# A change to a kernel

A Trainium2 kernel in raw Bass. Each change is traced through the code before it is run; then its result is given, and at the end why.

## The inputs

From the reference program:

~~~python
kernel_name = 'mk_gnn_ffn_d4_gnn_r32_06ce2b'
~~~

The reference program's inputs, by name, type and shape:

~~~text
x: float32 [3125, 256]
src: int32 [50000]
dst: int32 [50000]
edge_attr_50: float32 [50000, 50]
edge_type_8: int32 [50000]
edge_weight: float32 [50000]
node_vec: float32 [3125]
L0_gnn_weight: float32 [8, 8192]
L0_ffn_gate_w: float32 [256, 16]
L0_ffn_gate_b: float32 [16]
L0_ffn_w1: float32 [16, 256, 512]
L0_ffn_b1: float32 [16, 512]
L0_ffn_w2: float32 [16, 512, 256]
L0_ffn_b2: float32 [16, 256]
L0_ffn_gamma: float32 [256]
L0_ffn_beta: float32 [256]
L1_gnn_gat_w: float32 [256, 256]
L1_gnn_gat_a_src: float32 [4, 64]
L1_gnn_gat_a_tgt: float32 [4, 64]
L1_gnn_gat_b: float32 [256]
L1_gnn_ln_local_g: float32 [256]
L1_gnn_ln_local_b: float32 [256]
L1_gnn_ln_global_g: float32 [256]
L1_gnn_ln_global_b: float32 [256]
L1_gnn_ln2_g: float32 [256]
L1_gnn_ln2_b: float32 [256]
L1_gnn_in_proj_w: float32 [512, 256]
L1_gnn_conv_w: float32 [256, 4]
L1_gnn_conv_b: float32 [256]
L1_gnn_x_proj_w: float32 [48, 256]
L1_gnn_dt_proj_w: float32 [256, 16]
L1_gnn_dt_proj_b: float32 [256]
L1_gnn_A_log: float32 [256, 16]
L1_gnn_D_param: float32 [256]
L1_gnn_out_proj_w: float32 [256, 256]
L1_gnn_wl: float32 [256, 256]
L1_gnn_wg: float32 [256, 256]
L1_gnn_ff1_w: float32 [512, 256]
L1_gnn_ff1_b: float32 [512]
L1_gnn_ff2_w: float32 [256, 512]
L1_gnn_ff2_b: float32 [256]
L1_ffn_W_gat: float32 [256, 16]
L1_ffn_att_src: float32 [4, 4]
L1_ffn_att_dst: float32 [4, 4]
L1_ffn_b_gat: float32 [16]
L1_ffn_ln_gamma: float32 [16]
L1_ffn_ln_beta: float32 [16]
L1_ffn_W1: float32 [4, 256, 512]
L1_ffn_b1: float32 [4, 512]
L1_ffn_W2: float32 [4, 512, 256]
L1_ffn_b2: float32 [4, 256]
L1_ffn_edge_index: int32 [2, 32768]
L2_gnn_W: float32 [8, 256, 32]
L2_gnn_a: float32 [8, 64]
L2_ffn_gate_w: float32 [256, 8]
L2_ffn_gate_b: float32 [8]
L2_ffn_w1: float32 [8, 256, 1024]
L2_ffn_b1: float32 [8, 1024]
L2_ffn_w2: float32 [8, 1024, 256]
L2_ffn_b2: float32 [8, 256]
L3_gnn_mlp_w1: float32 [50, 256]
L3_gnn_mlp_b1: float32 [256]
L3_gnn_mlp_w2: float32 [256, 256]
L3_gnn_mlp_b2: float32 [256]
L3_gnn_lin1_w: float32 [256, 256]
L3_gnn_lin2_w: float32 [256, 256]
L3_gnn_lin2_b: float32 [256]
L3_gnn_lin_w: float32 [256, 256]
L3_gnn_lin_b: float32 [256]
L3_ffn_router_w1: float32 [256, 128]
L3_ffn_router_b1: float32 [128]
L3_ffn_router_w2: float32 [128, 6]
L3_ffn_router_b2: float32 [6]
L3_ffn_expert_w1: float32 [6, 256, 256]
L3_ffn_expert_b1: float32 [6, 256]
L3_ffn_expert_w2: float32 [6, 256, 256]
L3_ffn_expert_b2: float32 [6, 256]
L3_ffn_expert_w3: float32 [6, 256, 256]
L3_ffn_expert_b3: float32 [6, 256]
~~~

## The kernel

This version passes the check below. Parts that the changes do not touch are left out, as marked.

~~~python
import math
from contextlib import ExitStack
import numpy as np
import concourse.bass as bass
from concourse import mybir
ALU = mybir.AluOpType
ACT = mybir.ActivationFunctionType
AX_X = mybir.AxisListType.X
F32 = mybir.dt.float32
I32 = mybir.dt.int32
BF16 = mybir.dt.bfloat16
RMAX = bass.bass_isa.ReduceOp.max
ds = bass.ds
N, D, E = 3125, 256, 50000
P = 125
# ... lines 16 to 44 left out
    def sb(self, name, shape, dt=F32):
        self.k.uid += 1
        return self.ctx.enter_context(self.nc.sbuf_tensor(f"{name}_{self.k.uid}", shape, dt))
    def ps(self, name, shape, dt=F32):
        self.k.uid += 1
        return self.ctx.enter_context(self.nc.psum_tensor(f"{name}_{self.k.uid}", shape, dt))
# ... lines 51 to 68 left out
def split_index(nc, c, node, tile_of, lo, whole, size=P):
# ... lines 70 to 79 left out
        made, loaded = s.sem("made"), s.sem("loaded")
# ... lines 81 to 99 left out
KC = ECP // 4
def sort_edges(k, cols, edge, edge_w, small, fld, slot_i):
    nc = k.nc
    with stage(k) as s:
        dst_f, t_of, lo, whole = (s.sb(n, [128, ECP]) for n in ("dst_f", "t_of", "lo", "whole"))
# ... lines 105 to 107 left out
        tri, before, ones = s.sb("tri", [128, 128], BF16), s.sb("before", [KC, 4, EC], BF16), s.sb("ones_b", [128, 128], BF16)
        tot, wide = s.sb("tot", [KC, NT, 4], BF16), s.sb("wide", [KC, 3, 4, 128], BF16)
        cnt, part, nb, end, base, one = (s.sb(n, [128, NT]) for n in ("cnt", "part", "nb", "end", "base", "one"))
# ... lines 111 to 117 left out
        ps, ps_pos, ps_s = s.ps("ps", [P, 4, 512]), s.ps("ps_pos", [128, 2, 512]), s.ps("ps_s", [128, 512])
# ... lines 119 to 281 left out
        ps = s.ps("turned", [128, 4, 512])
# ... lines 283 to 315 left out
def make_records(k, fld, slot_i, attr_t, m_w1, m_b1, m_w2, m_b2, noise):
# ... lines 317 to 319 left out
    with stage(k) as s:
        attr = s.sb("attr", [K1, R, GE])
        hid, hs = s.sb("hid", [128, 2, 2, GE]), s.sb("hs", [128, 2, 2, GE])
# ... lines 323 to 325 left out
        w2, b2 = s.sb("w2", [128, 2, D]), s.sb("b2", [128, D])
        ps_h, ps_f = s.ps("ps_h", [128, 2, 2, 512]), s.ps("ps_f", [128, 2, G, D])
# ... lines 328 to 428 left out
        self.n_in, self.attr, self.w1, self.b1, self.w2, self.b2 = n_in, attr, w1, b1, w2, b2
# ... lines 430 to 439 left out
        ps = s.ps("ps", [P, G, 512])
# ... lines 441 to 458 left out
            both = s.sb("both", [128, G, H2])
# ... lines 460 to 671 left out
def attention_and_inputs(k, table, idx, acc, heads, vt, xn_d, cols, u, w_in, conv_w, conv_b, x_proj, dt_w, dt_b):
# ... lines 673 to 688 left out
    with stage(k) as s:
# ... lines 690 to 692 left out
        both = s.sb("both", [128, G, H2])
# ... lines 694 to 698 left out
        ps, ps_b, ps_v, weight = s.ps("ps", [P, 3, 512]), s.ps("ps_b", [128, G * 128]), s.ps("ps_v", [128, 512]), s.ps("weight", [128, G, heads])
# ... lines 700 to 704 left out
        loaded, made, in_mm, in_read, chain, convd, acted, exps, squared, used, summed = (
            s.sem(n) for n in ("loaded", "made", "in_mm", "in_read", "chain", "convd", "acted", "exps", "squared", "used", "summed"))
# ... lines 707 to 977 left out
def first_of_max(nc, dve, c, score, best, onehot, ramp, tmp, pick):
    L = score.shape[-1]
    wide = lambda a: a.unsqueeze(2).to_broadcast([P, NT, L])
# ... lines 981 to 985 left out
def gates(k, cols, gate, n_exp, w, bias, mode, router=None, scores=None, choice=None, also=()):
    nc = k.nc
    L = n_exp
    with stage(k) as s:
# ... lines 990 to 992 left out
        m1, m2, pick, w1, w2 = (s.sb(n, [P, NT]) for n in ("m1", "m2", "pick", "w1", "w2"))
        w_sb, b_sb = s.sb("w", [128, 2, L]), s.sb("b", [P, L])
        ps = s.ps("ps", [P, 512])
# ... lines 996 to 1001 left out
        with s.block() as block:
# ... lines 1003 to 1058 left out
            def _(dve):
                c = Chain(dve, chain)
                wide = lambda a: a.unsqueeze(2).to_broadcast([P, NT, L])
# ... lines 1062 to 1101 left out
def front(k, rows, cols, tokens_d, n_exp, w, bias, mode, choice, router=None, also=(), kept=()):
    nc = k.nc
    L = n_exp
    STEP = 5
    GROUPS = NT // STEP
    with stage(k) as s:
        sb3 = lambda n: s.sb(n, [P, NT, L])
        lg, tmp, oh1, oh2, rest, ramp = (sb3(n) for n in ("lg", "tmp", "oh1", "oh2", "rest", "ramp"))
        m1, m2, pick, w1, w2 = (s.sb(n, [P, NT]) for n in ("m1", "m2", "pick", "w1", "w2"))
# ... lines 1111 to 1113 left out
        ps_t, ps = s.ps("ps_t", [128, 4, 512]), s.ps("ps", [P, 512])
# ... lines 1115 to 1123 left out
        span = lambda g: slice(g * STEP, (g + 1) * STEP)
        with s.block() as block:
# ... lines 1126 to 1218 left out
            def _(dve):
                c = Chain(dve, chain)
                wide = lambda a: a.unsqueeze(2).to_broadcast([P, NT, L])
                def measure(g):
                    for t in range(g * STEP, (g + 1) * STEP):
                        c.step(nc.vector.bn_stats(stats[:, t, :], k.x[:, t, :]))
                    c.wait()
                    for t in range(g * STEP, (g + 1) * STEP):
                        c.step(nc.vector.bn_aggr(mv[:, t, :], stats[:, t, :]))
                    c.wait()
                    nc.vector.tensor_scalar(veps[:, span(g)], mv[:, span(g), 1], EPS, None, ALU.add).then_inc(var, 1)
# ... lines 1230 to 1274 left out
def route(k, choice, slot_i, block_i, token_i, to_i, n_exp, chosen, blocks, cut, capacity=None, loads=()):
    nc = k.nc
    L = n_exp
    LN, BR = cut.lanes, cut.rows
# ... lines 1279 to 1281 left out
    with stage(k) as s:
# ... lines 1283 to 1285 left out
        earlier = s.sb("earlier", [P, L, NT])
# ... lines 1287 to 1301 left out
        made, chain, summed, mm, marked, found, halved, places = (s.sem(n) for n in ("made", "chain", "summed", "mm", "marked", "found", "halved", "places"))
# ... lines 1303 to 1410 left out
def fetch_pairs(k, table, wt, rows, norm=None, out=None, sort=False):
    nc = k.nc
    STEP, R = 5, 4
    GROUPS = NT // STEP
    answers = table.rearrange("(q t p) f -> p q t f", q=2, p=P)
    with stage(k) as s:
# ... lines 1417 to 1419 left out
        span = lambda g: slice(g * STEP, (g + 1) * STEP)
        base = rows if norm else k.x
# ... lines 1422 to 1426 left out
            g_sb = s.sb("gamma", [P, D])
            g_in, var, sd, shifted, normed = (s.sem(n) for n in ("g_in", "var", "sd", "shifted", "normed"))
        with s.block() as block:
# ... lines 1430 to 1463 left out
            def _(dve):
                c = Chain(dve, chain)
                def weigh(g):
                    for q in range(2):
                        n = 2 * g + q
                        dve.wait_ge(got_in[n % R], 32 * (n // R + 1))
                        for t in range(g * STEP, (g + 1) * STEP):
                            if q:
                                dve.wait_ge(used, 2 * STEP * g + t % STEP + 1)
                            nc.vector.scalar_tensor_tensor(base[:, t, :], got[:, n % R, t % STEP, :], wt[:, q, t:t + 1], base[:, t, :], ALU.mult, ALU.add).then_inc(used, 1)
                    dve.wait_ge(used, 2 * STEP * (g + 1))
                def measure(g):
                    for t in range(g * STEP, (g + 1) * STEP):
                        c.step(nc.vector.bn_stats(stats[:, t, :], rows[:, t, :]))
                    c.wait()
                    for t in range(g * STEP, (g + 1) * STEP):
                        c.step(nc.vector.bn_aggr(mv[:, t, :], stats[:, t, :]))
                    c.wait()
                    nc.vector.tensor_scalar(veps[:, span(g)], mv[:, span(g), 1], EPS, None, ALU.add).then_inc(var, 1)
                def shifts(g):
                    dve.wait_ge(sd, g + 1)
                    c.link(nc.vector.reciprocal(rstd[:, span(g)], veps[:, span(g)]))
                    nc.vector.scalar_tensor_tensor(shift[:, span(g)], mv[:, span(g), 0], -1.0, rstd[:, span(g)], ALU.mult, ALU.mult).then_inc(shifted, 1)
# ... lines 1487 to 1501 left out
def fetch_rows(k, table, slot_i, wt, chosen, rows, norm=None, clean=None, out=None):
    nc = k.nc
    RING, STEP = 10, 5
    GROUPS = NT // STEP
    BIG = 3.4028234e38
    with stage(k) as s:
# ... lines 1508 to 1510 left out
        span = lambda g: slice(g * STEP, (g + 1) * STEP)
# ... lines 1512 to 1514 left out
            g_sb, b_sb = s.sb("gamma", [P, D]), s.sb("beta", [P, D])
# ... lines 1516 to 1518 left out
        with s.block() as block:
# ... lines 1520 to 1527 left out
            def _(sp):
                if norm:
                    sp.dma_start(b_sb[:], norm[1].partition_broadcast(P)).then_inc(g_in, 16)
                    sp.dma_start(g_sb[:], norm[0].partition_broadcast(P)).then_inc(g_in, 16)
# ... lines 1532 to 1547 left out
            def _(dve):
# ... lines 1549 to 1563 left out
                def measure(g):
                    for t in range(g * STEP, (g + 1) * STEP):
                        c.step(nc.vector.bn_stats(stats[:, t, :], rows[:, t, :]))
                    c.wait()
                    for t in range(g * STEP, (g + 1) * STEP):
                        c.step(nc.vector.bn_aggr(mv[:, t, :], stats[:, t, :]))
                    c.wait()
                    nc.vector.tensor_scalar(veps[:, span(g)], mv[:, span(g), 1], EPS, None, ALU.add).then_inc(var, 1)
                def shifts(g):
                    dve.wait_ge(sd, g + 1)
                    c.link(nc.vector.reciprocal(rstd[:, span(g)], veps[:, span(g)]))
                    nc.vector.scalar_tensor_tensor(shift[:, span(g)], mv[:, span(g), 0], -1.0, rstd[:, span(g)], ALU.mult, ALU.mult).then_inc(shifted, 1)
                def add(g):
                    wide = lambda a: a[:].unsqueeze(1).to_broadcast([P, STEP, D])
# ... lines 1578 to 1624 left out
def block_experts(k, table, token_i, result, block_i, x, blocks, cut, sort=False, shift=None, to_i=None, held=None, ahead=None):
    nc = k.nc
    FC = x.f // 128
    FM = 2 if x.wm is not None else 0
    TB, LN, BR = cut.tiles, cut.lanes, cut.rows
# ... lines 1630 to 1645 left out
    with stage(k) as s:
# ... lines 1647 to 1650 left out
        hid = s.sb("hid", [128, 2, FC, BR])
# ... lines 1652 to 1654 left out
        ps_t, ps_h, ps_o = s.ps("ps_t", [128, 2, 512]), s.ps("ps_h", [128, 4, 512]), s.ps("ps_o", [LN, 2, 512])
# ... lines 1656 to 1659 left out
        b2_in, t_mm, t_ev, h_mm, h_sb, o_mm, o_done, made = (s.sem(n) for n in ("b2_in", "t_mm", "t_ev", "h_mm", "h_sb", "o_mm", "o_done", "made"))
# ... lines 1661 to 1670 left out
        with s.block() as block:
            @block.sync
            def _(sp):
                sp.dma_start(b2[:], x.b2.partition_broadcast(LN)).then_inc(b2_in, 16)
# ... lines 1675 to 1691 left out
            def _(pe):
# ... lines 1693 to 1712 left out
                def middle(n):
                    pe.wait_ge(h_sb, fill["up", n, FC - 1] + 1)
# ... lines 1715 to 1720 left out
                def down(n):
# ... lines 1722 to 1727 left out
                    last, count = (mid, FM) if FM else (hid, FC)
                    for t in range(TB):
# ... lines 1730 to 1732 left out
                        for c in range(count):
                            ins = nc.tensor.matmul(ps_o[:, m % 2, 0:D], last[:, n % 2, c, t * LN:(t + 1) * LN], weights(c), start=c == 0, stop=c == count - 1)
                        ins.then_inc(o_mm, 1)
# ... lines 1736 to 1749 left out
            def _(act):
                def up(n):
                    act.wait_ge(w_in[load_of(n) % R], 16 * (load_of(n) // R + 1))
                    for f in range(FC):
                        at = fill["up", n, f]
                        act.wait_ge(h_mm, at + 1)
                        nc.scalar.activation(hid[:, n % 2, f, :], ps_h[:, at % 4, 0:BR], x.func, bias=part(n, x.at_b1 + f, 1)).then_inc(h_sb, 1)
                def middle(n):
                    for f in range(FM):
                        at = fill["mid", n, f]
                        act.wait_ge(h_mm, at + 1)
                        nc.scalar.activation(mid[:, n % 2, f, :], ps_h[:, at % 4, 0:BR], x.func, bias=part(n, x.at_bm + f, 1)).then_inc(h_sb, 1)
                up(0)
                if sort:
                    act.dma_start(keys[:], k.keys_d.partition_broadcast(P)).then_inc(keys_in, 16)
                if shift is not None:
                    act.dma_start(shift_sb[:], shift.partition_broadcast(P)).then_inc(shift_in, 16)
# ... lines 1767 to 1772 left out
            def _(dve):
                if cleared:
                    nc.vector.memset(zero[:], 0.0).then_inc(made, 1)
                def columns(n):
                    dve.wait_ge(t_mm, n + 1)
                    nc.vector.tensor_copy(xT[:, n % 2, :, :], ps_t[:, n % 2, 0:2 * BR].rearrange("p (c n) -> p c n", c=2)).then_inc(t_ev, 1)
                def answers(n):
# ... lines 1780 to 1785 left out
                    for t in range(TB):
                        m = TB * n + t
                        dve.wait_ge(o_mm, m + 1)
                        nc.vector.tensor_tensor(y[:, n % 2, t, :], ps_o[:, m % 2, 0:D], b2[:, e * D:(e + 1) * D] if ahead else b2[:, ds(e * D, D)], ALU.add).then_inc(o_done, 1)
                def place(t, half, c):
                    me, edge = k.key[:, t:t + 1], t * P
                    lo, hi = (0, HALF) if half == 0 else (HALF, N)
                    if edge > lo:
                        at = slice(lo, min(edge, hi))
                        c.link(nc.vector.tensor_scalar(junk[:, at], keys[:, at], me, None, ALU.is_le, ALU.add, accum_out=parts[:, 2 * half, t:t + 1]))
                    if edge < hi:
                        at = slice(max(edge, lo), hi)
# ... lines 1798 to 1808 left out
                for n in range(blocks):
# ... lines 1810 to 1820 left out
                    if shift is not None and n >= blocks - 7 and n < blocks - 2:
                        at = slice(5 * (n - blocks + 7), 5 * (n - blocks + 8))
# ... lines 1823 to 1825 left out
            def _(pool):
                if sort:
                    nc.gpsimd.memset(before[:], 1.0).then_inc(ready, 1)
                    pool.wait_ge(ready, 1)
                    nc.gpsimd.affine_select(out=before[:], in_=before[:], compare_op=ALU.is_gt, fill=0.0, base=0,
# ... lines 1831 to 1865 left out
class Experts:
    def __init__(self, n, f, func, w1, b1, w2, b2, wm=None, bm=None):
        self.n, self.f, self.func, self.w1, self.b1, self.w2, self.b2, self.wm, self.bm = n, f, func, w1, b1, w2, b2, wm, bm
def finish_norm(k, v, add=None, gamma=None, beta=None, to_x=True, width=D, also=()):
    nc = k.nc
    with stage(k) as s:
# ... lines 1872 to 1874 left out
        g_sb, b_sb = s.sb("gamma", [P, width]), s.sb("beta", [P, width])
        g_in, chain, var, sd, shifted, normed, scaled, moved = (s.sem(n) for n in ("g_in", "chain", "var", "sd", "shifted", "normed", "scaled", "moved"))
        into = k.x if to_x else v
        with s.block() as block:
            @block.sync
            def _(sp):
                sp.dma_start(g_sb[:], gamma.partition_broadcast(P)).then_inc(g_in, 16)
                sp.dma_start(b_sb[:], beta.partition_broadcast(P)).then_inc(g_in, 16)
# ... lines 1883 to 1895 left out
            def _(dve):
# ... lines 1897 to 1913 left out
                for t in range(0, NT, STEP):
                    wide = lambda a: a[:].unsqueeze(1).to_broadcast([P, STEP, width])
                    dve.wait_ge(normed, t + STEP)
                    nc.vector.tensor_tensor(v[:, t:t + STEP, :], v[:, t:t + STEP, :], wide(g_sb), ALU.mult).then_inc(scaled, 1)
                    dve.wait_ge(scaled, t // STEP + 1)
                    c.step(nc.vector.tensor_tensor(into[:, t:t + STEP, :], v[:, t:t + STEP, :], into[:, t:t + STEP, :] if to_x else wide(b_sb), ALU.add))
# ... lines 1920 to 1928 left out
def head(k, rows, cols, proj, w, width, table, heads=0, a_src=None, a_tgt=None, vt=None, src_out=None, tgt=None, top_all=None,
# ... lines 1930 to 1934 left out
    STEP = 5
    GROUPS = NT // STEP
    kept = width + heads if tgt is not None else width
    with stage(k) as s:
# ... lines 1939 to 1941 left out
        ps_t, ps = s.ps("ps_t", [128, 4, 512]), s.ps("ps", [P, 4, 512])
        w_in, chain, var, sd, rows_done, turned, copied, mm, evac, stored, kept_rows, shifted = (
            s.sem(n) for n in ("w_in", "chain", "var", "sd", "rows_done", "turned", "copied", "mm", "evac", "stored", "kept_rows", "shifted"))
        wa_done, topped, spread, lowered, raised, out, listed = (s.sem(n) for n in ("wa_done", "topped", "spread", "lowered", "raised", "out", "listed"))
# ... lines 1946 to 1954 left out
        span = lambda g: slice(g * STEP, (g + 1) * STEP)
        src_cols, tgt_cols = proj[:, :, width:width + heads], proj[:, :, width + heads:W]
        table_rows = table.rearrange("(t p) f -> p t f", p=P)
        with s.block() as block:
            @block.sync
            def _(sp):
                sp.dma_start(w_sb[:, :, 0:width], w.rearrange("(c p) f -> p c f", p=128)).then_inc(w_in, 16)
                if heads:
                    sp.dma_start(a_sb[:, 0, :], a_src.partition_broadcast(128)).then_inc(w_in, 16)
                    sp.dma_start(a_sb[:, 1, :], a_tgt.partition_broadcast(128)).then_inc(w_in, 16)
                if bias is not None:
                    sp.dma_start(b_sb[:], bias.partition_broadcast(P)).then_inc(w_in, 16)
# ... lines 1967 to 1977 left out
                if vt is not None:
                    sp.wait_ge(raised, 2)
# ... lines 1980 to 1994 left out
            def _(pe):
                def turn(t):
# ... lines 1997 to 1999 left out
                    nc.tensor.transpose(ps_t[:, t % 4, 0:P], rows[:, t, 0:128], k.ident[0:P, 0:P])
                    nc.tensor.transpose(ps_t[:, t % 4, P:2 * P], rows[:, t, 128:256], k.ident[0:P, 0:P]).then_inc(turned, 1)
# ... lines 2002 to 2017 left out
            def _(act):
# ... lines 2019 to 2021 left out
                def copy(t):
                    act.wait_ge(turned, t + 1)
                    nc.scalar.activation(cols[:, :, t * P:(t + 1) * P], ps_t[:, t % 4, 0:2 * P].rearrange("p (c n) -> p c n", c=2), ACT.Copy).then_inc(copied, 1)
# ... lines 2025 to 2035 left out
                if vt is not None:
                    act.wait_ge(lowered, 1)
                    nc.scalar.activation(u[:, :, 0:heads], low_src[:], ACT.Exp).then_inc(raised, 1)
                    nc.scalar.activation(u[:, :, heads:H2], low_src[:], ACT.Exp, scale=0.2).then_inc(raised, 1)
# ... lines 2040 to 2042 left out
            def _(dve):
                c = Chain(dve, chain)
                def measure(g):
                    for t in range(g * STEP, (g + 1) * STEP):
                        c.step(nc.vector.bn_stats(stats[:, t, :], k.x[:, t, :]))
                    c.wait()
                    for t in range(g * STEP, (g + 1) * STEP):
                        c.step(nc.vector.bn_aggr(mv[:, t, :], stats[:, t, :]))
                    c.wait()
                    nc.vector.tensor_scalar(veps[:, span(g)], mv[:, span(g), 1], EPS, None, ALU.add).then_inc(var, 1)
# ... lines 2053 to 2057 left out
                measure(0)
                measure(1)
# ... lines 2060 to 2065 left out
                for g in range(1, GROUPS):
                    if g + 1 < GROUPS:
                        measure(g + 1)
# ... lines 2069 to 2080 left out
                if vt is not None:
                    dve.wait_ge(spread, 1)
                    wide = top_all[:].unsqueeze(1).to_broadcast([P, NT, heads])
                    nc.vector.tensor_tensor(low_src[:], src_cols, wide, ALU.subtract).then_inc(lowered, 1)
                    c.link(nc.vector.tensor_tensor(low_tgt[:], tgt_cols, wide, ALU.add))
                    c.link(nc.vector.tensor_scalar(vt[:, :, 0:heads], low_tgt[:], 0.8, 0.0, ALU.mult, ALU.min))
                    nc.vector.tensor_scalar(vt[:, :, heads:H2], low_tgt[:], -0.8, 0.0, ALU.mult, ALU.min).then_inc(lowered, 1)
def divide(k, agg, out, heads, eps, add=None, bias=None, width=D):
    nc = k.nc
    HD = width // heads
    with stage(k) as s:
# ... lines 2092 to 2095 left out
        with s.block() as block:
            @block.sync
            def _(sp):
                if bias is not None:
                    sp.dma_start(b_sb[:], bias.partition_broadcast(P)).then_inc(b_in, 16)
# ... lines 2101 to 2129 left out
def local_branch(k, agg, rows, xn_rows, local_d, heads, gamma, beta, bias):
    nc = k.nc
    HD = D // heads
    STEP = 5
    GROUPS = NT // STEP
    with stage(k) as s:
        den, inv = s.sb("den", [P, NT, heads]), s.sb("inv", [P, NT, heads])
        consts = s.sb("consts", [P, 3, D])
# ... lines 2138 to 2140 left out
        loaded, chain, raised, summed, lows, highs, used, var, sd, shifted, normed, done, stored = (
            s.sem(n) for n in ("loaded", "chain", "raised", "summed", "lows", "highs", "used", "var", "sd", "shifted", "normed", "done", "stored"))
        rows_in = [s.sem(f"rows_in{g}") for g in range(GROUPS)]
        span = lambda g: slice(g * STEP, (g + 1) * STEP)
        wide = lambda q: consts[:, q, :].unsqueeze(1).to_broadcast([P, STEP, D])
        with s.block() as block:
            @block.sync
            def _(sp):
                for q, v in enumerate((gamma, beta, bias)):
                    sp.dma_start(consts[:, q, :], v.partition_broadcast(P)).then_inc(loaded, 16)
# ... lines 2151 to 2159 left out
            def _(pool):
                pool.wait_ge(loaded, 48)
                for g in range(GROUPS):
                    pool.wait_ge(rows_in[g], 32)
                    nc.gpsimd.tensor_tensor(rows[:, span(g), :], rows[:, span(g), :], wide(2), ALU.add).then_inc(raised, 1)
            @block.scalar
            def _(act):
                def parts(g):
                    act.wait_ge(summed, g + 1)
# ... lines 2169 to 2182 left out
            def _(dve):
                c = Chain(dve, chain)
                def add(g):
# ... lines 2186 to 2189 left out
                    dve.wait_ge(raised, g + 1)
                    nc.vector.tensor_tensor(rows[:, span(g), :], agg[:, span(g), 0:D], rows[:, span(g), :], ALU.add).then_inc(summed, 1)
                def measure(g):
                    dve.wait_ge(lows, g + 1)
                    c.link(nc.vector.tensor_scalar(low[:, g % 2, :, :], low[:, g % 2, :, :], 1.0, -1.0, ALU.min, ALU.add))
                    dve.wait_ge(highs, g + 1)
                    nc.vector.tensor_tensor(rows[:, span(g), :], low[:, g % 2, :, :], high[:, g % 2, :, :], ALU.add).then_inc(used, 1)
                    dve.wait_ge(used, g + 1)
                    for t in range(g * STEP, (g + 1) * STEP):
                        c.step(nc.vector.bn_stats(stats[:, t, :], rows[:, t, :]))
                    c.wait()
                    for t in range(g * STEP, (g + 1) * STEP):
                        c.step(nc.vector.bn_aggr(mv[:, t, :], stats[:, t, :]))
                def scale(g):
                    dve.wait_ge(normed, (g + 1) * STEP)
                    c.link(nc.vector.tensor_tensor(rows[:, span(g), :], rows[:, span(g), :], wide(0), ALU.mult))
                    nc.vector.tensor_tensor(rows[:, span(g), :], rows[:, span(g), :], wide(1), ALU.add).then_inc(done, 1)
# ... lines 2207 to 2209 left out
                for g in range(GROUPS):
                    if g + 1 < GROUPS:
                        add(g + 1)
                    measure(g)
                c.wait()
                nc.vector.tensor_scalar(veps[:], mv[:, :, 1], EPS, None, ALU.add).then_inc(var, 1)
                dve.wait_ge(sd, 1)
                c.link(nc.vector.reciprocal(rstd[:], veps[:]))
                nc.vector.scalar_tensor_tensor(shift[:], mv[:, :, 0], -1.0, rstd[:], ALU.mult, ALU.mult).then_inc(shifted, 1)
                dve.wait_ge(loaded, 48)
                for g in range(GROUPS):
                    scale(g)
def global_tail(k, local_d, y_d, xn_d, gamma, beta, wl, wg, w1_d, b1_d, w2_d, b2_d, gamma2, beta2):
    nc = k.nc
# ... lines 2224 to 2229 stand in the diff
    span = lambda g: slice(g * STEP, (g + 1) * STEP)
    at_turn = lambda g: g * (TURNS + TURNS_H) - (TURNS_H if g else 0)
    at_turn_h = lambda g: at_turn(g + 1) + (TURNS if g + 1 < GROUPS else 0)
    with stage(k) as s:
        xn, y, local = (s.sb(n, [P, NT, D]) for n in ("xn", "y", "local"))
# ... lines 2235 to 2244 stand in the diff
            s.sem(n) for n in ("attn_done", "turned", "copied", "m_mm", "gated", "gate_used", "h_done", "h_mm", "relued", "o_mm", "v_done"))
        y_in, xn_in, local_in = ([s.sem(f"{n}{g}") for g in range(GROUPS)] for n in ("y_in", "xn_in", "local_in"))
        wide = lambda q: consts[:, q, :].unsqueeze(1).to_broadcast([P, STEP, D])
# ... lines 2248 to 2261 stand in the diff
                        sp.dma_start(w_mix[:, 0:2, :], wl.rearrange("(c p) f -> p c f", p=128)).then_inc(w_in, 16)
                        sp.dma_start(w_mix[:, 2:4, :], wg.rearrange("(c p) f -> p c f", p=128)).then_inc(w_in, 16)
                        sp.dma_start(w1[:], w1_d[0].rearrange("(c p) f -> p c f", p=128)).then_inc(w_in, 16)
                        sp.dma_start(b1[:], b1_d).then_inc(w_in, 16)
# ... lines 2266 to 2282 stand in the diff
                def room(n):
                    if n >= 2:
                        pe.wait_ge(copied, n - 1)
                def turn(g):
                    pe.wait_ge(local_in[g], 32)
                    pe.wait_ge(attn_done, g + 1)
                    for j in range(STEP):
                        n, t = at_turn(g) + j, g * STEP + j
                        room(n)
                        for q, rows in enumerate((local, y)):
                            for c in range(2):
                                ins = nc.tensor.transpose(ps_t[:, n % 2, (2 * q + c) * P:(2 * q + c + 1) * P], rows[:, t, c * 128:(c + 1) * 128], k.ident[0:P, 0:P])
                        ins.then_inc(turned, 1)
                def turn_h(g):
# ... lines 2297 to 2316 stand in the diff
                    for f in range(FC):
                        for q, (lo, m) in enumerate(PARTS):
                            n = g * RELUS + f * len(PARTS) + q
                            if n >= 2:
                                pe.wait_ge(relued, n - 1)
                            for c in range(2):
                                ins = nc.tensor.matmul(ps_h[:, n % 2, 0:m], w1[:, c, f * 128:(f + 1) * 128], h_cols[:, c, lo:lo + m], start=c == 0, stop=c == 1)
                            ins.then_inc(h_mm, 1)
# ... lines 2325 to 2335 stand in the diff
                        turn(g)
                    if g:
                        turn_h(g - 1)
                    if g < GROUPS:
                        if g == 0:
                            pe.wait_ge(w_in, 16 * WEIGHTS)
                        mix(g)
                    if g:
# ... lines 2344 to 2346 left out
            def _(act):
                def normal(v, g):
                    act.wait_ge(var[v], g + 1)
                    nc.scalar.activation(veps[:, v, span(g)], veps[:, v, span(g)], ACT.Sqrt).then_inc(sd[v], 1)
                    act.wait_ge(shifted[v], g + 1)
                    for t in range(g * STEP, (g + 1) * STEP):
                        nc.scalar.activation(y[:, t, :], y[:, t, :], ACT.Identity, bias=shift[:, v, t:t + 1], scale=rstd[:, v, t:t + 1]).then_inc(normed[v], 1)
                def copy(g):
                    for j in range(STEP):
                        n = at_turn(g) + j
                        act.wait_ge(turned, n + 1)
                        nc.scalar.activation(pair_cols[:, :, j * P:(j + 1) * P], ps_t[:, n % 2, 0:4 * P].rearrange("p (c n) -> p c n", c=4), ACT.Copy).then_inc(copied, 1)
                def copy_h(g):
                    for q in range(TURNS_H):
                        n, two = at_turn_h(g) + q, min(2, STEP - 2 * q)
# ... lines 2362 to 2372 stand in the diff
                            n = g * RELUS + f * len(PARTS) + q
# ... lines 2374 to 2396 stand in the diff
                    for t in range(g * STEP, (g + 1) * STEP):
# ... lines 2398 to 2409 stand in the diff
                def mixed(g):
# ... lines 2411 to 2442 stand in the diff
LOG1P = (((2.32168651, 0.432406789), (1.42473573, 2.70210317), (0.0822518061, 3.25746822), (-1.00935771, 1.10606219)), 0.00523269429)
def selective_scan(k, xc, z, dt, u, a_log, d_param, w_out, table):
    nc = k.nc
    SN, CH, R = STATES, 447, 4
    CUTS = [(lo, min(lo + CH, N)) for lo in range(0, N, CH)]
    STEPS = len(CUTS) * SN
    PROJECT_AT, KEEP_AT, MOVE_AT = (4, 9), (6, 11), (11, 15)
    done_by = [0] + [hi // P for _, hi in CUTS]
    pair_of = lambda c, e: [t for t in range(done_by[c], done_by[c + 1]) if (t - done_by[c]) // 2 == e]
    moved_before = lambda n: sum(len(pair_of(q // 2, q % 2)) for q in range(n) if q % 2 == n % 2)
    with stage(k) as s:
# ... lines 2454 to 2459 left out
        gated, p_mm, p_read, moved = s.sem("gated"), s.sem("p_mm"), s.sem("p_read"), [s.sem(f"moved{e}") for e in range(2)]
        loaded, raised, negated, exps, carried, ins_done, c_done, scanned, prods, y_mm, y_read = (
            s.sem(n) for n in ("loaded", "raised", "negated", "exps", "carried", "ins", "c_done", "scanned", "prods", "y_mm", "y_read"))
# ... lines 2463 to 2466 left out
        both = lambda row, m: row.unsqueeze(1).to_broadcast([128, 2, m])
        with s.block() as block:
            @block.sync
            def _(sp):
# ... lines 2471 to 2474 left out
                for n in range(STEPS):
# ... lines 2476 to 2479 left out
                    sp.dma_start(rows[:, n % R, :, 0:hi - lo], k.bc_d[:, n % SN, lo:hi].partition_broadcast(128)).then_inc(row_in[n % R], 16)
# ... lines 2481 to 2484 left out
            def _(pool):
                def move(c, e):
                    pool.wait_ge(p_read, 2 * c + e + 1)
                    for i, t in enumerate(pair_of(c, e)):
# ... lines 2489 to 2502 left out
            def _(pe):
                def products(c, e):
                    pe.wait_ge(gated, c + 1)
                    if c or e:
                        pe.wait_ge(p_read, 2 * c + e)
                    for i, t in enumerate(pair_of(c, e)):
# ... lines 2509 to 2525 left out
            def _(act):
# ... lines 2527 to 2531 left out
                def outputs(n):
                    act.wait_ge(row_in[n % R], 16 * (n // R + 1))
                    nc.scalar.activation(row_c[:, 0:size(n)], rows[:, n % R, 1, 0:size(n)], ACT.Copy).then_inc(c_done, 1)
                act.wait_ge(loaded, 48)
                nc.scalar.activation(A[:], al[:], ACT.Exp).then_inc(raised, 1)
# ... lines 2537 to 2544 left out
                outputs(0)
                decays(1)
                for n in range(STEPS):
# ... lines 2548 to 2551 left out
                    if n + 1 < STEPS:
                        act.wait_ge(prods, n + 1)
                        outputs(n + 1)
# ... lines 2555 to 2559 left out
            def _(dve):
                dve.wait_ge(raised, 1)
# ... lines 2562 to 2579 left out
                def finish(c):
                    lo, hi = CUTS[c]
                    dve.wait_ge(y_mm, SN * (c + 1))
                    dve.wait_ge(pair_in[c], 32)
                    for h in range(2):
                        ins = nc.vector.scalar_tensor_tensor(xc[:, h, lo:hi], xc[:, h, lo:hi], dp[:, h:h + 1], ps_y[:, h, 0:hi - lo], ALU.mult, ALU.add)
                    ins.then_inc(y_read, 1)
                    dve.wait_ge(y_read, c + 1)
                    nc.vector.tensor_tensor(z[:, :, lo:hi], xc[:, :, lo:hi], z[:, :, lo:hi], ALU.mult).then_inc(gated, 1)
                scan(0)
                for n in range(STEPS):
                    if n + 1 < STEPS:
                        scan(n + 1)
                    if n % SN == 0 and n:
                        finish(n // SN - 1)
                    product(n)
                finish(len(CUTS) - 1)
def small_edge_sums(k, table, tgt, top, agg, src_c, dst_c):
# ... lines 2598 to 2603 left out
    with stage(k) as s:
        idx, dsti = s.sb("idx", [Q, GT], I32), s.sb("dsti", [Q, GT], I32)
        dstf, tile_of, lo, minus_lo = (s.sb(n, [Q, GT]) for n in ("dstf", "tile_of", "lo", "minus_lo"))
# ... lines 2607 to 2617 left out
        ps_s, ps_q, weighed, ps = s.ps("ps_s", [Q, 2, 2, 512]), s.ps("ps_q", [Q, 512]), s.ps("weighed", [Q, 2, 512]), s.ps("ps", [P, 512])
        loaded, made, chain, known, topped = (s.sem(n) for n in ("loaded", "made", "chain", "known", "topped"))
# ... lines 2620 to 2624 left out
        with s.block() as block:
            @block.sync
            def _(sp):
# ... lines 2628 to 2630 left out
                for g in range(LG):
                    if g >= 2:
                        sp.wait_ge(far_done, g - 1)
                    sp.dma_start(lo_rows[:, g % 2, :], k.ffn_lo_r[g * J * Q:(g + 1) * J * Q].partition_broadcast(P)).then_inc(row_in[g % 2], 16)
            @block.gpsimd
            def _(pool):
                nc.gpsimd.iota(r125[:], [[1, P]], base=0, channel_multiplier=0, allow_small_or_imprecise_dtypes=True).then_inc(made, 1)
                nc.gpsimd.iota(r25[:], [[1, NT]], base=0, channel_multiplier=0, allow_small_or_imprecise_dtypes=True).then_inc(made, 1)
                nc.gpsimd.iota(minus_p[:], [[0, 1]], base=0, channel_multiplier=-1, allow_small_or_imprecise_dtypes=True).then_inc(made, 1)
# ... lines 2640 to 2801 left out
def two_linears(k, agg, wa, ba, wb, bb):
    nc = k.nc
    GROUPS = [(t, min(t + 4, NT)) for t in range(0, NT, 4)]
    NG = len(GROUPS)
    with stage(k) as s:
# ... lines 2807 to 2810 left out
        ps_t, ps_a, ps_b = s.ps("ps_t", [128, 2, 512]), s.ps("ps_a", [128, 2, 2, 512]), s.ps("ps_b", [P, 2, 512])
        loaded, biased, turned, copied, a_mm, a_read, exped, logged, hidden, b_mm, added = (
            s.sem(n) for n in ("loaded", "biased", "turned", "copied", "a_mm", "a_read", "exped", "logged", "hidden", "b_mm", "added"))
        width = lambda g: (GROUPS[g][1] - GROUPS[g][0]) * P
        with s.block() as block:
            @block.sync
            def _(sp):
                sp.dma_start(b_b[:], bb.partition_broadcast(P)).then_inc(loaded, 16)
# ... lines 2819 to 2827 left out
            def _(pe):
                def turn(g):
                    for t in range(*GROUPS[g]):
                        if t >= 2:
                            pe.wait_ge(copied, t - 1)
                        nc.tensor.transpose(ps_t[:, t % 2, 0:P], agg[:, t, 0:128], k.ident[0:P, 0:P])
                        nc.tensor.transpose(ps_t[:, t % 2, P:2 * P], agg[:, t, 128:256], k.ident[0:P, 0:P]).then_inc(turned, 1)
# ... lines 2835 to 2879 left out
            def _(dve):
                def copies(g):
                    for t in range(*GROUPS[g]):
# ... lines 2883 to 2886 left out
                        nc.vector.tensor_copy(cols[:, g % 2, :, j * P:(j + 1) * P], ps_t[:, t % 2, 0:2 * P].rearrange("p (c n) -> p c n", c=2)).then_inc(copied, 1)
# ... lines 2888 to 2988 left out
            global_tail(k, tiles("local"), tiles("sorted"), tiles("xn"), a["L1_gnn_ln_global_g"], a["L1_gnn_ln_global_b"], a["wl"], a["wg"],
                            a["ff1_w"], a["ff1_b"], a["ff2_w"], a["L1_gnn_ff2_b"], a["L1_gnn_ln2_g"], a["L1_gnn_ln2_b"])
# ... lines 2991 to 3036 left out
def layouts(v):
    def col(e, fill=0):
        return np.concatenate([e, np.full(ECP * 128 - E, fill, e.dtype)]).reshape(ECP, 128).T
    hid = lambda b: np.ascontiguousarray(b.reshape(b.shape[0], -1, 128).transpose(0, 2, 1).reshape(b.shape[0] * 128, -1))
# ... lines 3041 to 3077 left out
~~~

## The check

Each version is built for the chip and then run in the instruction-level simulator with its race detector on. The run must end, and the outputs must be finite and agree with the reference within bounds. A version can fail by a data race, a semaphore race, a deadlock, NaN or inf, wrong values, a read of memory that it has not written, or a refusal by the build. The simulator fills memory that was never written with NaN and refuses most reads of bytes that still belong to an earlier tile. The race detector takes semaphore waits and drains, with what follows from them, as order. Queue order serves between TensorE's matmuls and transposes, except in the row-tile case below; on another engine it does not order a compute instruction's write after an earlier compute instruction's read, whatever the distance. It also counts as data races, when nothing orders them, two engines on one PSUM bank and 32-partition quadrant, reads included; two matmuls from different row tiles of one tiling mode into one bank and quadrant; and two Pool instructions in which different Q7 cores both read or both write the same 16 partitions, the cores being counted from each operand's start partition. A wait on an engine's compute instruction covers its earlier compute instructions. Most reads of SBUF or PSUM bytes last written under another tensor's name are refused, padding included.

## Change 1, to the kernel above

~~~diff
--- before.py
+++ after.py
@@ -2224,6 +2224,8 @@
     STEP, F = 5, 512
     GROUPS, FC = NT // STEP, 4
     PARTS = ((0, 3 * P), (3 * P, 2 * P))
+    TWOS = ((0, 2), (2, 4), (4, STEP))
+    U = len(TWOS)
     TURNS, TURNS_H = STEP, (STEP + 1) // 2
     RELUS = FC * len(PARTS)
     WEIGHTS = 5
@@ -2235,10 +2237,10 @@
         consts = s.sb("consts", [P, 5, D])
         w_mix, w1, w2, b1 = s.sb("w_mix", [128, 4, D]), s.sb("w1", [128, 2, F]), s.sb("w2", [128, FC, D]), s.sb("b1", [128, FC])
         pair_cols, h_cols = s.sb("pair_cols", [128, 4, STEP * P]), s.sb("h_cols", [128, 2, STEP * P])
-        hid, gate, base = s.sb("hid", [128, FC, STEP * P]), s.sb("gate", [P, 2, D]), s.sb("base", [P, 2, STEP, D])
+        hid, gate, base = s.sb("hid", [128, FC, STEP * P]), s.sb("gate", [P, STEP, D]), s.sb("base", [P, 2, STEP, D])
         stats, mv = s.sb("stats", [P, 2, NT, 6]), s.sb("mv", [P, 2, NT, 2])
         veps, rstd, shift = (s.sb(n, [P, 2, NT]) for n in ("veps", "rstd", "shift"))
-        ps_t, ps_m, ps_h, ps_o = s.ps("ps_t", [128, 2, 512]), s.ps("ps_m", [P, 2, 512]), s.ps("ps_h", [128, 2, 512]), s.ps("ps_o", [P, 2, 512])
+        ps_t, ps_m, ps_h, ps_o = s.ps("ps_t", [128, 2, 512]), s.ps("ps_m", [P, 2, 2, D]), s.ps("ps_h", [128, 2, 512]), s.ps("ps_o", [P, 2, 2, D])
         loaded, w_in, chain, summed, raised, based = (s.sem(n) for n in ("loaded", "w_in", "chain", "summed", "raised", "based"))
         var, sd, shifted, normed = ([s.sem(f"{n}{v}") for v in range(2)] for n in ("var", "sd", "shifted", "normed"))
         attn_done, turned, copied, m_mm, gated, gate_used, h_done, h_mm, relued, o_mm, v_done = (
@@ -2248,14 +2250,13 @@
         with s.block() as block:
             @block.sync
             def _(sp):
+                for q in (3, 0, 1, 2, 4):
+                    sp.dma_start(consts[:, q, :], (gamma, beta, gamma2, beta2, b2_d)[q].partition_broadcast(P)).then_inc(loaded, 16)
                 for g in range(GROUPS):
                     for lo, hi in SPLIT:
                         sp.dma_start(y[lo:hi, span(g), :], y_d[lo:hi, span(g), :]).then_inc(y_in[g], 16)
                     for lo, hi in SPLIT:
                         sp.dma_start(xn[lo:hi, span(g), :], xn_d[lo:hi, span(g), :]).then_inc(xn_in[g], 16)
-                    if g == 0:
-                        for q, v in enumerate((gamma, beta, gamma2, beta2, b2_d)):
-                            sp.dma_start(consts[:, q, :], v.partition_broadcast(P)).then_inc(loaded, 16)
                     for lo, hi in SPLIT:
                         sp.dma_start(local[lo:hi, span(g), :], local_d[lo:hi, span(g), :]).then_inc(local_in[g], 16)
                     if g == 0:
@@ -2266,17 +2267,19 @@
                         sp.dma_start(w2[:], w2_d[0].rearrange("(c p) f -> p c f", p=128)).then_inc(w_in, 16)
             @block.gpsimd
             def _(pool):
+                pool.wait_ge(loaded, 80)
                 for g in range(GROUPS):
+                    if g < 3:
+                        nc.gpsimd.tensor_tensor(k.x[:, span(g), :], k.x[:, span(g), :], wide(3), ALU.add).then_inc(raised, 1)
                     pool.wait_ge(y_in[g], 32)
                     pool.wait_ge(xn_in[g], 32)
                     nc.gpsimd.tensor_tensor(y[:, span(g), :], y[:, span(g), :], xn[:, span(g), :], ALU.add).then_inc(summed, 1)
-                pool.wait_ge(loaded, 80)
                 for g in range(GROUPS):
-                    nc.gpsimd.tensor_tensor(k.x[:, span(g), :], k.x[:, span(g), :], wide(3), ALU.add).then_inc(raised, 1)
-                for g in range(GROUPS):
-                    pool.wait_ge(h_done, STEP * (g + 1))
+                    pool.wait_ge(h_done, U * (g + 1))
+                    if g in (1, 2):
+                        nc.gpsimd.tensor_tensor(k.x[:, span(g + 2), :], k.x[:, span(g + 2), :], wide(3), ALU.add).then_inc(raised, 1)
                     if g >= 2:
-                        pool.wait_ge(v_done, STEP * (g - 1))
+                        pool.wait_ge(v_done, U * (g - 1))
                     nc.gpsimd.tensor_tensor(base[:, g % 2, :, :], local[:, span(g), :], wide(4), ALU.add).then_inc(based, 1)
             @block.tensor
             def _(pe):
@@ -2297,20 +2300,20 @@
                     for q in range(TURNS_H):
                         n = at_turn_h(g) + q
                         room(n)
+                        pe.wait_ge(h_done, g * U + q + 1)
                         for j in range(2 * q, min(2 * q + 2, STEP)):
                             t = g * STEP + j
-                            pe.wait_ge(h_done, t + 1)
                             for c in range(2):
                                 ins = nc.tensor.transpose(ps_t[:, n % 2, (2 * c + j % 2) * P:(2 * c + j % 2 + 1) * P], local[:, t, c * 128:(c + 1) * 128], k.ident[0:P, 0:P])
                         ins.then_inc(turned, 1)
                 def mix(g):
                     for j in range(STEP):
-                        t = g * STEP + j
+                        n = g * U + j // 2
                         pe.wait_ge(copied, at_turn(g) + j + 1)
-                        if t >= 2:
-                            pe.wait_ge(gated, t - 1)
+                        if n >= 2 and j % 2 == 0:
+                            pe.wait_ge(gated, n - 1)
                         for c in range(4):
-                            ins = nc.tensor.matmul(ps_m[:, t % 2, 0:D], pair_cols[:, c, j * P:(j + 1) * P], w_mix[:, c, :], start=c == 0, stop=c == 3)
+                            ins = nc.tensor.matmul(ps_m[:, n % 2, j % 2, :], pair_cols[:, c, j * P:(j + 1) * P], w_mix[:, c, :], start=c == 0, stop=c == 3)
                         ins.then_inc(m_mm, 1)
                 def up(g):
                     pe.wait_ge(copied, at_turn_h(g) + TURNS_H)
@@ -2325,11 +2328,11 @@
                 def down(g):
                     pe.wait_ge(relued, (g + 1) * RELUS)
                     for j in range(STEP):
-                        t = g * STEP + j
-                        if t >= 2:
-                            pe.wait_ge(v_done, t - 1)
+                        n = g * U + j // 2
+                        if n >= 2 and j % 2 == 0:
+                            pe.wait_ge(v_done, n - 1)
                         for c in range(FC):
-                            ins = nc.tensor.matmul(ps_o[:, t % 2, 0:D], hid[:, c, j * P:(j + 1) * P], w2[:, c, :], start=c == 0, stop=c == FC - 1)
+                            ins = nc.tensor.matmul(ps_o[:, n % 2, j % 2, :], hid[:, c, j * P:(j + 1) * P], w2[:, c, :], start=c == 0, stop=c == FC - 1)
                         ins.then_inc(o_mm, 1)
                 for g in range(GROUPS + 1):
                     if g < GROUPS:
@@ -2362,11 +2365,12 @@
                         act.wait_ge(turned, n + 1)
                         nc.scalar.activation(h_cols[:, :, 2 * q * P:(2 * q + two) * P], ps_t[:, n % 2, 0:4 * P].rearrange("p (c n) -> p c n", c=2)[:, :, 0:two * P], ACT.Copy).then_inc(copied, 1)
                 def gates(g):
-                    for t in range(g * STEP, (g + 1) * STEP):
-                        act.wait_ge(m_mm, t + 1)
-                        if t >= 2:
-                            act.wait_ge(gate_used, t - 1)
-                        nc.scalar.activation(gate[:, t % 2, :], ps_m[:, t % 2, 0:D], ACT.Sigmoid).then_inc(gated, 1)
+                    for i, (lo, hi) in enumerate(TWOS):
+                        n = g * U + i
+                        act.wait_ge(m_mm, g * STEP + hi)
+                        if g:
+                            act.wait_ge(h_done, n - U + 1)
+                        nc.scalar.activation(gate[:, lo:hi, :], ps_m[:, n % 2, 0:hi - lo, :], ACT.Sigmoid).then_inc(gated, 1)
                 def relus(g):
                     for f in range(FC):
                         for q, (lo, m) in enumerate(PARTS):
@@ -2374,23 +2378,27 @@
                             act.wait_ge(h_mm, n + 1)
                             nc.scalar.activation(hid[:, f, lo:lo + m], ps_h[:, n % 2, 0:m], ACT.Relu, bias=b1[:, f:f + 1]).then_inc(relued, 1)
                 normal(0, 0)
+                normal(0, 1)
                 act.wait_ge(w_in, 16 * WEIGHTS)
-                for g in range(GROUPS + 1):
+                for g in range(GROUPS + 2):
                     if g < GROUPS:
                         copy(g)
-                    if g:
+                    if 1 <= g <= GROUPS:
                         copy_h(g - 1)
-                    if g + 1 < GROUPS:
-                        normal(0, g + 1)
                     if g < GROUPS:
                         gates(g)
-                    if g:
+                    if g >= 2:
+                        normal(1, g - 2)
+                    if 1 <= g <= GROUPS:
                         relus(g - 1)
-                        normal(1, g - 1)
+                    if g + 2 < GROUPS:
+                        normal(0, g + 2)
             @block.vector
             def _(dve):
                 c = Chain(dve, chain)
                 def measure(v, g):
+                    if v == 0:
+                        dve.wait_ge(summed, g + 1)
                     for t in range(g * STEP, (g + 1) * STEP):
                         c.step(nc.vector.bn_stats(stats[:, v, t, :], y[:, t, :]))
                     c.wait()
@@ -2398,12 +2406,11 @@
                         c.step(nc.vector.bn_aggr(mv[:, v, t, :], stats[:, v, t, :]))
                     c.wait()
                     nc.vector.tensor_scalar(veps[:, v, span(g)], mv[:, v, span(g), 1], EPS, None, ALU.add).then_inc(var[v], 1)
+                def shifts(v, g):
                     dve.wait_ge(sd[v], g + 1)
                     c.link(nc.vector.reciprocal(rstd[:, v, span(g)], veps[:, v, span(g)]))
                     nc.vector.scalar_tensor_tensor(shift[:, v, span(g)], mv[:, v, span(g), 0], -1.0, rstd[:, v, span(g)], ALU.mult, ALU.mult).then_inc(shifted[v], 1)
                 def attention(g):
-                    dve.wait_ge(summed, g + 1)
-                    measure(0, g)
                     dve.wait_ge(normed[0], (g + 1) * STEP)
                     c.link(nc.vector.tensor_tensor(y[:, span(g), :], y[:, span(g), :], wide(0), ALU.mult))
                     nc.vector.tensor_tensor(y[:, span(g), :], y[:, span(g), :], wide(1), ALU.add).then_inc(attn_done, 1)
@@ -2411,32 +2418,46 @@
                     dve.wait_ge(turned, at_turn(g) + TURNS)
                     dve.wait_ge(attn_done, g + 1)
                     c.link(nc.vector.tensor_tensor(local[:, span(g), :], local[:, span(g), :], y[:, span(g), :], ALU.subtract))
-                    for t in range(g * STEP, (g + 1) * STEP):
-                        dve.wait_ge(gated, t + 1)
-                        nc.vector.tensor_tensor(local[:, t, :], local[:, t, :], gate[:, t % 2, :], ALU.mult).then_inc(gate_used, 1)
-                        dve.wait_ge(gate_used, t + 1)
-                        nc.vector.tensor_tensor(local[:, t, :], local[:, t, :], y[:, t, :], ALU.add).then_inc(h_done, 1)
+                    for i, (lo, hi) in enumerate(TWOS):
+                        n, at = g * U + i, slice(g * STEP + lo, g * STEP + hi)
+                        dve.wait_ge(gated, n + 1)
+                        nc.vector.tensor_tensor(local[:, at, :], local[:, at, :], gate[:, lo:hi, :], ALU.mult).then_inc(gate_used, 1)
+                        dve.wait_ge(gate_used, n + 1)
+                        nc.vector.tensor_tensor(local[:, at, :], local[:, at, :], y[:, at, :], ALU.add).then_inc(h_done, 1)
+                def outputs(g):
+                    dve.wait_ge(based, g + 1)
+                    for i, (lo, hi) in enumerate(TWOS):
+                        n = g * U + i
+                        dve.wait_ge(o_mm, g * STEP + hi)
+                        nc.vector.tensor_tensor(y[:, g * STEP + lo:g * STEP + hi, :], ps_o[:, n % 2, 0:hi - lo, :], base[:, g % 2, lo:hi, :], ALU.add).then_inc(v_done, 1)
+                    dve.wait_ge(v_done, (g + 1) * U)
+                    measure(1, g)
                 def finish(g):
-                    dve.wait_ge(based, g + 1)
-                    for t in range(g * STEP, (g + 1) * STEP):
-                        dve.wait_ge(o_mm, t + 1)
-                        nc.vector.tensor_tensor(y[:, t, :], ps_o[:, t % 2, 0:D], base[:, g % 2, t % STEP, :], ALU.add).then_inc(v_done, 1)
-                    dve.wait_ge(v_done, (g + 1) * STEP)
-                    measure(1, g)
                     dve.wait_ge(normed[1], (g + 1) * STEP)
                     c.link(nc.vector.tensor_tensor(y[:, span(g), :], y[:, span(g), :], wide(2), ALU.mult))
                     dve.wait_ge(raised, g + 1)
                     c.step(nc.vector.tensor_tensor(k.x[:, span(g), :], k.x[:, span(g), :], y[:, span(g), :], ALU.add))
                 dve.wait_ge(loaded, 80)
+                measure(0, 0)
+                shifts(0, 0)
+                measure(0, 1)
                 attention(0)
-                for g in range(GROUPS + 1):
-                    if g + 1 < GROUPS:
-                        attention(g + 1)
+                shifts(0, 1)
+                attention(1)
+                for g in range(GROUPS + 2):
+                    if g >= 2:
+                        outputs(g - 2)
+                    if g + 2 < GROUPS:
+                        measure(0, g + 2)
                     if g < GROUPS:
                         dve.wait_ge(local_in[g], 32)
                         mixed(g)
-                    if g:
-                        finish(g - 1)
+                    if g >= 2:
+                        shifts(1, g - 2)
+                        finish(g - 2)
+                    if g + 2 < GROUPS:
+                        shifts(0, g + 2)
+                        attention(g + 2)
 STATES, DT_RANK = 16, 16
 BC = 2 * STATES
 DT_ROW = BC
~~~

### Trace

1. The diff, hunk by hunk.
- Constants: `TWOS` = (0,2),(2,4),(4,5) and `U` = 3.
- Buffers: `gate` goes from 2 to 5 rows of D. `ps_m` and `ps_o` become `[P, 2, 2, D]`.
- sync: the five `consts` loads move to the front, in the order 3,0,1,2,4.
- Pool: `loaded` is awaited first, the `k.x` adds are split 3 + 2, and the `h_done`/`v_done` thresholds use U.
- PE: `turn_h`, `mix` and `down` count in units.
- ACT: `gates` works per unit, the loop runs to GROUPS + 2, and the `normal` calls move.
- DVE: `measure` is split into `measure` and `shifts`, `outputs` is split from `finish`, `mixed` works per unit, and the loop is re-ordered.

2. Space. One row pair of `ps_m` is 2*256*4 = 2048 bytes, exactly one bank, so `ps_m` still takes 2 banks and `ps_o` 2. With `ps_t` and `ps_h` the total is 8 banks. In SBUF `gate` grows by 3 KiB per partition; the whole total cannot be formed from the printed lines.

3. Two accumulation groups in one bank: does the start of j=1 destroy j=0? By the Trainium skill's PSUM page, a first matmul clears written bits over the whole bank, not data, and harm comes only if the other group is still open. `mix` issues all four c for j=0 before j=1, and `down` does likewise. The columns are disjoint, so the j=0 sums survive.

4. `ps_m` bank conflicts. ACT reads unit n after `act.wait_ge(m_mm, g * STEP + hi)`: unit 0 needs 2, unit 1 needs 4, unit 2 needs 5, unit 3 needs 7. Thus both tiles of the bank are finished. PE re-enters a bank only after `gated` >= n-1: unit 2 waits for 1, unit 3 for 2, unit 14 for 13. Parity carries on across groups, since U=3 gives unit 3 bank 1 after unit 2 in bank 0. No overlap.

5. `ps_o`. DVE reads after `o_mm` reaches g*5+hi; PE re-enters after `v_done` >= n-1. Unit 14 waits for 13, which covers unit 12 in bank 0. Ordered.

6. `gate` reuse: rows lo:hi are rewritten in group g after `h_done` >= n-U+1. For unit 3 that is 1, and unit 0's `h_done` add is issued after the wait on `gate_used`, so the multiply that read `gate` is complete. The dropped ACT wait on `gate_used` is covered.

7. `turn_h`: q waits for `g * U + q + 1` and reads tiles 2q, 2q+1. Unit q is exactly those tiles (q=2: tile 4 alone). The last is 15 at g=4, q=2, and h_done totals 15.

8. Does `relus(g-1)` overwrite `hid` while `down(g-2)` reads it? In each trip from g=2, `normal(1, g - 2)` comes before `relus(g - 1)`. It waits for `var[1]` >= g-1, which `outputs(g-2)` signals after waiting for `o_mm` up to (g-1)*5. All of `down(g-2)` is done. At g=5, `normal(1,3)` guards `relus(4)`. Closed.

9. `h_cols` and `pair_cols`. `copy_h(g-1)` follows `relus(g-2)`, whose `h_mm` waits cover every read by `up(g-2)`. `copy(g)` follows `gates(g-1)`, which waited for `m_mm` of 5g. Both rewrites are ordered.

10. `y`. Pool writes it under `summed`, now awaited inside `measure(0, g)`. The bn chain is waited before `var[0]`, so ACT's in-place `normal` follows the reads. Later `outputs(g)` overwrites rows that `mixed(g)` and PE's `turn(g)` read. Its `o_mm` wait comes from PE after `turn(g)`; `down(g)` depends on `relued`, `h_mm`, `copied`, `turned` and finally `h_done` of all three units. Both readers are done. `measure(1,g)` waits for `v_done` 3(g+1).

11. `base` and `k.x`. `base[g % 2]` is rewritten after `v_done` >= 3(g-1): at g=2 that is 3, all of group 0. `raised` increments run 0,1,2 in the first Pool loop, then 3 and 4 at second-loop trips 1 and 2, so `finish(g)`'s `raised` >= g+1 names the right group. `wide(3)` and `wide(4)` follow `loaded` 80, the full total of five loads.

12. Deadlock, prologue. DVE `measure(0,0)` releases ACT's sqrt; `shifts(0,0)` releases the five Identities; `measure(0,1)` comes before `attention(0)`. ACT `normal(0,1)` then waits for shifted 2, given after `attention(0)`. No cycle.

13. Trip 0: PE turns and mixes group 0, ACT copies and gates, DVE `measure(0,2)` then `mixed(0)`. ACT `normal(0,2)` finds var 3; DVE `shifts(0,2)` comes after `mixed(0)`, whose gates are done. It proceeds.

14. Trip 1: could `down(0)` block everything? Its unit 2 needs `v_done` 1 from `outputs(0)`, DVE trip 2. DVE must first end `mixed(1)`, `shifts(0,3)` and `attention(3)`, which need ACT `gates(1)`, `relus(0)`, `normal(0,3)`. These need PE `mix(1)` and `up(0)`, both issued before `down(0)`. DVE then gets `based` 1 (Pool needs only `h_done` 3) and `o_mm` 2, and PE is released.

15. Trip 2: `outputs(0)` lets PE do `turn(2)`, whose `attn_done` 3 came in trip 0. `mixed(2)` uses `gates(2)`; then ACT `normal(1,0)` and DVE `shifts(1,0)`, `finish(0)` meet. ACT `relus(1)` needs `up(1)`, before `down(1)`; then `normal(0,4)` meets `shifts(0,4)`. `down(1)` stops at unit 5 for `v_done` 4, given at trip 3.

16. Last trips: at g=5 DVE runs `outputs(3)`, freeing unit 11 (`v_done` 10), then PE `turn_h(4)`; ACT `copy_h(4)`, `normal(1,3)`, `relus(4)`. At g=6 `outputs(4)` has `based` 5 (Pool needs `v_done` 9) and unit 14's wait for 13 is met; `normal(1,4)` and `finish(4)` close. All loops end.

17. Operand rules: `outputs` has one PSUM and one SBUF input on DVE, ACT reads PSUM into SBUF, and Pool touches SBUF only. Each is legal.

18. Weighing: no fault is met. The riskiest access is `relus` rewriting `hid`, closed by `normal(1, g - 2)` ahead of it; next is the `down`/`outputs` cross-wait, which resolves. The Chain helper's body is left out. The forecast is that the version passes.

Verdict before the run: it passes the check (chance of passing: 90 in 100).

### Result

The version passed the check. It also gave the right result on a Trainium2 chip.

## Why change 1 passed

A near version failed with a data race:

~~~text
PsumBankConflict: PSUM bank conflict (core 0): Activation READ(ps_m_458) and the earlier PE WRITE(ps_m_458) both use PSUM bank 2, partitions 0-31, and nothing orders them: the earlier instruction is PE instruction #4718 and engine Activation is only synchronized with PE instructions through #4714.
Prior Instruction I-44006 :  PE Matmult out=[dt.float32@ps_m_458_set+256:[[1024, 125], [1, 256]]] in=[dt.float32@w_mix_443_set+768:[[1024, 128], [1, 256]], dt.float32@pair_cols_447_set+2000:[[2500, 128], [1, 125]]] start_tensor_calc=False stop_tensor_calc=True tile_size=(128, 128) tile_position=(0, 0)  update:S[m_mm_478]++1
[cut]
~~~

From that version to this one (the hunks that bear on the fault; 2 others are left out):

~~~diff
--- before.py
+++ after.py
@@ -2225,4 +2225,6 @@
     GROUPS, FC = NT // STEP, 4
     PARTS = ((0, 3 * P), (3 * P, 2 * P))
+    TWOS = ((0, 2), (2, 4), (4, STEP))
+    U = len(TWOS)
     TURNS, TURNS_H = STEP, (STEP + 1) // 2
     RELUS = FC * len(PARTS)
@@ -2239,5 +2241,5 @@
         stats, mv = s.sb("stats", [P, 2, NT, 6]), s.sb("mv", [P, 2, NT, 2])
         veps, rstd, shift = (s.sb(n, [P, 2, NT]) for n in ("veps", "rstd", "shift"))
-        ps_t, ps_m, ps_h, ps_o = s.ps("ps_t", [128, 2, 512]), s.ps("ps_m", [P, 4, D]), s.ps("ps_h", [128, 2, 512]), s.ps("ps_o", [P, 4, D])
+        ps_t, ps_m, ps_h, ps_o = s.ps("ps_t", [128, 2, 512]), s.ps("ps_m", [P, 2, 2, D]), s.ps("ps_h", [128, 2, 512]), s.ps("ps_o", [P, 2, 2, D])
         loaded, w_in, chain, summed, raised, based = (s.sem(n) for n in ("loaded", "w_in", "chain", "summed", "raised", "based"))
         var, sd, shifted, normed = ([s.sem(f"{n}{v}") for v in range(2)] for n in ("var", "sd", "shifted", "normed"))
@@ -2307,10 +2309,10 @@
                 def mix(g):
                     for j in range(STEP):
-                        t = g * STEP + j
+                        n = g * U + j // 2
                         pe.wait_ge(copied, at_turn(g) + j + 1)
-                        if t >= 4:
-                            pe.wait_ge(gated, t - 3)
+                        if n >= 2 and j % 2 == 0:
+                            pe.wait_ge(gated, n - 1)
                         for c in range(4):
-                            ins = nc.tensor.matmul(ps_m[:, t % 4, :], pair_cols[:, c, j * P:(j + 1) * P], w_mix[:, c, :], start=c == 0, stop=c == 3)
+                            ins = nc.tensor.matmul(ps_m[:, n % 2, j % 2, :], pair_cols[:, c, j * P:(j + 1) * P], w_mix[:, c, :], start=c == 0, stop=c == 3)
                         ins.then_inc(m_mm, 1)
                 def up(g):
@@ -2327,9 +2329,9 @@
                     pe.wait_ge(relued, (g + 1) * RELUS)
                     for j in range(STEP):
-                        t = g * STEP + j
-                        if t >= 4:
-                            pe.wait_ge(v_done, t - 3)
+                        n = g * U + j // 2
+                        if n >= 2 and j % 2 == 0:
+                            pe.wait_ge(v_done, n - 1)
                         for c in range(FC):
-                            ins = nc.tensor.matmul(ps_o[:, t % 4, :], hid[:, c, j * P:(j + 1) * P], w2[:, c, :], start=c == 0, stop=c == FC - 1)
+                            ins = nc.tensor.matmul(ps_o[:, n % 2, j % 2, :], hid[:, c, j * P:(j + 1) * P], w2[:, c, :], start=c == 0, stop=c == FC - 1)
                         ins.then_inc(o_mm, 1)
                 for g in range(GROUPS + 1):
@@ -2364,9 +2366,10 @@
                         nc.scalar.activation(h_cols[:, :, 2 * q * P:(2 * q + two) * P], ps_t[:, n % 2, 0:4 * P].rearrange("p (c n) -> p c n", c=2)[:, :, 0:two * P], ACT.Copy).then_inc(copied, 1)
                 def gates(g):
-                    for t in range(g * STEP, (g + 1) * STEP):
-                        act.wait_ge(m_mm, t + 1)
-                        if t >= STEP:
-                            act.wait_ge(gate_used, t - STEP + 1)
-                        nc.scalar.activation(gate[:, t % STEP, :], ps_m[:, t % 4, :], ACT.Sigmoid).then_inc(gated, 1)
+                    for i, (lo, hi) in enumerate(TWOS):
+                        n = g * U + i
+                        act.wait_ge(m_mm, g * STEP + hi)
+                        if g:
+                            act.wait_ge(h_done, n - U + 1)
+                        nc.scalar.activation(gate[:, lo:hi, :], ps_m[:, n % 2, 0:hi - lo, :], ACT.Sigmoid).then_inc(gated, 1)
                 def relus(g):
                     for f in range(FC):
@@ -2416,15 +2419,17 @@
                     dve.wait_ge(attn_done, g + 1)
                     c.link(nc.vector.tensor_tensor(local[:, span(g), :], local[:, span(g), :], y[:, span(g), :], ALU.subtract))
-                    for t in range(g * STEP, (g + 1) * STEP):
-                        dve.wait_ge(gated, t + 1)
-                        nc.vector.tensor_tensor(local[:, t, :], local[:, t, :], gate[:, t % STEP, :], ALU.mult).then_inc(gate_used, 1)
-                        dve.wait_ge(gate_used, t + 1)
-                        nc.vector.tensor_tensor(local[:, t, :], local[:, t, :], y[:, t, :], ALU.add).then_inc(h_done, 1)
+                    for i, (lo, hi) in enumerate(TWOS):
+                        n, at = g * U + i, slice(g * STEP + lo, g * STEP + hi)
+                        dve.wait_ge(gated, n + 1)
+                        nc.vector.tensor_tensor(local[:, at, :], local[:, at, :], gate[:, lo:hi, :], ALU.mult).then_inc(gate_used, 1)
+                        dve.wait_ge(gate_used, n + 1)
+                        nc.vector.tensor_tensor(local[:, at, :], local[:, at, :], y[:, at, :], ALU.add).then_inc(h_done, 1)
                 def outputs(g):
                     dve.wait_ge(based, g + 1)
-                    for t in range(g * STEP, (g + 1) * STEP):
-                        dve.wait_ge(o_mm, t + 1)
-                        nc.vector.tensor_tensor(y[:, t, :], ps_o[:, t % 4, :], base[:, g % 2, t % STEP, :], ALU.add).then_inc(v_done, 1)
-                    dve.wait_ge(v_done, (g + 1) * STEP)
+                    for i, (lo, hi) in enumerate(TWOS):
+                        n = g * U + i
+                        dve.wait_ge(o_mm, g * STEP + hi)
+                        nc.vector.tensor_tensor(y[:, g * STEP + lo:g * STEP + hi, :], ps_o[:, n % 2, 0:hi - lo, :], base[:, g % 2, lo:hi, :], ALU.add).then_inc(v_done, 1)
+                    dve.wait_ge(v_done, (g + 1) * U)
                     measure(1, g)
                 def finish(g):
~~~

The easiest break is two output tiles sharing one PSUM bank. A `[P, 2, 2, D]` tile puts two 256-column fp32 rows, 2048 bytes, in each bank, and PE writes the second without waiting for a read of the first, so here a reader must wait for both rows. `act.wait_ge(m_mm, g * STEP + hi)` does this: the first unit waits for 2. In the other direction, `pe.wait_ge(gated, n - 1)` keeps PE out of the bank until its previous unit has been read.

The near version's `ps_m` of `[P, 4, D]` has the same bytes and also two rows per bank, but it waited per row: `act.wait_ge(m_mm, t + 1)`, with PE held only by `if t >= 4`. The message fits. The PE write lands at `ps_m_458_set+256`, the odd row of bank 2. Its operands `w_mix_443_set+768` and `pair_cols_447_set+2000` are c = 3, j = 1. Activation is synchronized only through #4714, four matmuls earlier, so it was likely reading row 0 while PE wrote row 1; disjoint columns do not help.

The deciding rule, that two engines may not touch one bank and 32-partition quadrant unordered, stands in the message, and the Trainium skill's PSUM page gives the same rule for the chip. The near `ps_o` code had the same pattern; the printed message does not cover it.

The trace in hindsight. The forecast was right. Step 4 decided it: it recounted the `m_mm` thresholds 2, 4, 5 and 7 and the `gated` threshold n-1, which together close the near version's conflict; step 5 does the same for `ps_o`. Steps 14 to 16 rest partly on left-out lines, since the calls of `up` and `down` in PE's loop are not printed, and steps 10 and 18 rely on the unprinted `Chain` body. The result settles both doubts for this build: no deadlock arose and the `Chain` waits sufficed.

To carry over. When several output tiles are packed into one PSUM bank and quadrant, and the writer goes from one to the next without waiting for the read of the one before, check that the reader waits for the last matmul into that bank and that the next writer waits for the last read of it; a reader's wait per tile then leaves the bank shared.
